# A change to a kernel

A Trainium2 kernel in Tile for eight cores. Each change is traced through the code before it is run; then its result is given, and at the end why.

## The reference

~~~python
import numpy as np
import jax
import jax.numpy as jnp
def _softmax(x, axis=-1):
    return jax.nn.softmax(x, axis=axis)
def _gelu(x):
    return jax.nn.gelu(x, approximate=True)
def _silu(x):
    return jax.nn.silu(x)
def _sigmoid(x):
    return jax.nn.sigmoid(x)
def _layernorm(x, axis=-1, eps=1e-05):
    m = jnp.mean(x, axis=axis, keepdims=True)
    v = jnp.var(x, axis=axis, keepdims=True)
    return (x - m) / jnp.sqrt(v + eps)
def _scatter_add(tgt, idx, src, axis=0):
    return tgt.at[idx].add(src)
def _segment_sum(src, seg, n):
    return jax.ops.segment_sum(src, seg, n)
kernel_name = 'mk_flamingo_gated_d1_seqx_r8_8b3bd0'
def setup_float32(seed: int=0):
    np.random.seed(seed)
    _w = jnp.asarray
    def _rec_inputs():
        import jax
        import jax.numpy as jnp
        _rk = jax.random.key(0)
        x = 7.22e-05 + 1 * jax.random.normal(jax.random.fold_in(_rk, 1), (2, 256, 256), jnp.float32)
        _lenS = 256 - jax.random.randint(jax.random.fold_in(_rk, 7), (2,), 0, max(1, 256 // 4) + 1, jnp.int32)
        _lenS2 = 512 - jax.random.randint(jax.random.fold_in(_rk, 8), (2,), 0, max(1, 512 // 4) + 1, jnp.int32)
        _ctx_512P = jax.random.normal(jax.random.fold_in(_rk, 11), (2, 16, 64), jnp.float32)
        _ctx_512c = jax.random.dirichlet(jax.random.fold_in(_rk, 511), 0.3 * jnp.ones((16,), jnp.float32), (2, 512))
        _ctx_512t = jnp.einsum('bsk,bkd->bsd', _ctx_512c, _ctx_512P)
        _ctx_512t = _ctx_512t * jax.lax.rsqrt(jnp.mean(jnp.square(_ctx_512t)) + 1e-12) * 0.953939
        ctx_512 = -0.000514642 + 1.00011 * (_ctx_512t + 0.3 * jax.random.normal(jax.random.fold_in(_rk, 611), (2, 512, 64), jnp.float32))
        _g = jax.random.normal(jax.random.fold_in(_rk, 9001), (2, 1), jnp.float32)
        _g = jnp.sign(_g) * jnp.maximum(jnp.abs(_g), 1.0) + (_g == 0) * 1.0
        g_xattn = _g[0]
        g_ffn = _g[1]
        return (x, ctx_512, g_xattn, g_ffn)
    x, ctx_512, g_xattn, g_ffn = _rec_inputs()
    def _L0_xattn_setup():
        import jax, jax.numpy as jnp
        import numpy as np
        B, S, H, NH, L = (2, 256, 256, 16, 64)
        HD = H // NH
        key = jax.random.key(0)
        k1, k2, k3, k4, k5 = jax.random.split(key, 5)
        scale = 0.02
        return {'q': jax.random.normal(k1, (B, S, H), dtype=jnp.float32), 'latent_kv': jax.random.normal(k2, (B, S, L), dtype=jnp.float32), 'Wq': jax.random.normal(k3, (H, H), dtype=jnp.float32) * scale, 'Wkv_expand': jax.random.normal(k4, (2 * H, L), dtype=jnp.float32) * scale, 'Wout': jax.random.normal(k5, (H, H), dtype=jnp.float32) * scale}
    _L0_xattn_all = _L0_xattn_setup()
    _L0_xattn_in = {k: v for k, v in _L0_xattn_all.items() if k in ('Wq', 'Wkv_expand', 'Wout')}
    del _L0_xattn_all
    def _L0_ffn_setup():
        import jax, jax.numpy as jnp
        import numpy as np
        TOP_K = 8
        CAPACITY = 128
        key = jax.random.key(0)
        k1, k2, k3, k4 = jax.random.split(key, 4)
        B, S, H, E, I = (2, 128, 256, 64, 96)
        hidden_states = jax.random.normal(k1, (B, S, H), dtype=jnp.float32)
        router_weight = jax.random.normal(k2, (E, H), dtype=jnp.float32) * 0.02
        gate_up_proj = jax.random.normal(k3, (E, H, 2 * I), dtype=jnp.float32) * 0.02
        down_proj = jax.random.normal(k4, (E, I, H), dtype=jnp.float32) * 0.02
        return {'hidden_states': hidden_states, 'router_weight': router_weight, 'gate_up_proj': gate_up_proj, 'down_proj': down_proj}
    _L0_ffn_all = _L0_ffn_setup()
    _L0_ffn_in = {k: v for k, v in _L0_ffn_all.items() if k in ('router_weight', 'gate_up_proj', 'down_proj')}
    del _L0_ffn_all
    return {'x': x, 'ctx_512': ctx_512, 'g_xattn': g_xattn, 'g_ffn': g_ffn, 'L0_xattn_Wq': _L0_xattn_in['Wq'], 'L0_xattn_Wkv_expand': _L0_xattn_in['Wkv_expand'], 'L0_xattn_Wout': _L0_xattn_in['Wout'], 'L0_ffn_router_weight': _L0_ffn_in['router_weight'], 'L0_ffn_gate_up_proj': _L0_ffn_in['gate_up_proj'], 'L0_ffn_down_proj': _L0_ffn_in['down_proj']}
def reference_float32(x, ctx_512, g_xattn, g_ffn, L0_xattn_Wq, L0_xattn_Wkv_expand, L0_xattn_Wout, L0_ffn_router_weight, L0_ffn_gate_up_proj, L0_ffn_down_proj):
    import jax
    import jax.numpy as jnp
    def _L0_xattn_ref(q, latent_kv, Wq, Wkv_expand, Wout):
        import jax, jax.numpy as jnp
        import numpy as np
        B, S, H, NH, L = (2, 256, 256, 16, 64)
        HD = H // NH
        b, sq, _ = q.shape
        sk = latent_kv.shape[1]
        qp = q @ Wq.T
        kv = latent_kv @ Wkv_expand.T
        k, v = jnp.split(kv, 2, axis=-1)
        qh = qp.reshape(b, sq, NH, HD).transpose(0, 2, 1, 3)
        kh = k.reshape(b, sk, NH, HD).transpose(0, 2, 1, 3)
        vh = v.reshape(b, sk, NH, HD).transpose(0, 2, 1, 3)
        inv_sqrt_d = 1.0 / jnp.sqrt(jnp.float32(HD))
        scores = jnp.einsum('bhqd,bhkd->bhqk', qh, kh) * inv_sqrt_d
        causal = jnp.tril(jnp.ones((sq, sk), dtype=bool))
        scores = jnp.where(causal, scores, jnp.finfo(scores.dtype).min)
        attn = jax.nn.softmax(scores, axis=-1)
        out = jnp.einsum('bhqk,bhkd->bhqd', attn, vh)
        out = out.transpose(0, 2, 1, 3).reshape(b, sq, H)
        return out @ Wout.T
    def _L0_ffn_ref(hidden_states, router_weight, gate_up_proj, down_proj):
        import jax, jax.numpy as jnp
        import numpy as np
        TOP_K = 8
        CAPACITY = 128
        B, S, H = hidden_states.shape
        E = router_weight.shape[0]
        K, C = (TOP_K, CAPACITY)
        x = hidden_states.reshape(-1, H)
        logits = x @ router_weight.T
        probs = jax.nn.softmax(logits, axis=-1)
        topw, topi = jax.lax.top_k(probs, K)
        topw = topw / jnp.sum(topw, axis=-1, keepdims=True)
        flat_e = topi.reshape(-1)
        oh = jax.nn.one_hot(flat_e, E, dtype=jnp.int32)
        pos = jnp.take_along_axis(jnp.cumsum(oh, axis=0), flat_e[:, None], axis=1)[:, 0] - 1
        x_rep = jnp.repeat(x, K, axis=0)
        xe = jnp.zeros((E, C, H), x.dtype).at[flat_e, pos].set(x_rep, mode='drop')
        gu = jnp.einsum('ech,ehf->ecf', xe, gate_up_proj)
        g, u = jnp.split(gu, 2, axis=-1)
        h = jax.nn.silu(g) * u
        ye = jnp.einsum('eci,eih->ech', h, down_proj)
        valid = pos < C
        y_flat = jnp.where(valid[:, None], ye[flat_e, jnp.minimum(pos, C - 1)], 0.0)
        y = jnp.sum(y_flat.reshape(-1, K, H) * topw.reshape(-1, K)[..., None], axis=1)
        return y.reshape(B, S, H)
    x = x + jnp.tanh(g_xattn[0]) * _L0_xattn_ref(_layernorm(x, axis=-1), ctx_512, L0_xattn_Wq, L0_xattn_Wkv_expand, L0_xattn_Wout)
    x = x + jnp.tanh(g_ffn[0]) * _L0_ffn_ref(_layernorm(x, axis=-1), L0_ffn_router_weight, L0_ffn_gate_up_proj, L0_ffn_down_proj)
    return x
_drawn_inputs = setup_float32
def setup_float32(seed=0):
    import zlib
    import numpy as np
    out = dict(_drawn_inputs(seed))
    spreads = {}
    factors = {'L0_xattn_Wq': 8.0,
     'L0_xattn_Wkv_expand': 2.689,
     'L0_xattn_Wout': 2.8,
     'L0_ffn_router_weight': 8.0,
     'L0_ffn_gate_up_proj': 8.0,
     'L0_ffn_down_proj': 8.0}
    for name, (base, spread) in spreads.items():
        noise = np.random.default_rng([zlib.crc32(name.encode()), seed]).standard_normal(out[name].shape)
        drawn = base * np.exp(spread * noise) if base else spread * noise
        out[name] = jnp.asarray(drawn.astype(out[name].dtype))
    for name, factor in factors.items():
        out[name] = (out[name] * factor).astype(out[name].dtype)
    return out
def setup_inputs():
    return {k: jnp.asarray(v).astype(jnp.bfloat16) for k, v in setup_float32(0).items()}
def reference(**inputs):
    out = reference_float32(**{k: v.astype(jnp.float32) for k, v in inputs.items()})
    return jax.tree.map(lambda v: v.astype(jnp.bfloat16), out)
~~~

## The kernel

This version passes the check below. Lines that stand in the diff are not repeated here, as marked.

~~~python
# ... lines 1 to 9 stand in the diff
GROUPS = [list(range(8))]
NEG = -1.0e30
def input_shard_spec():
    core = ("core_a", "core_b", "hbm")
    return {
        "x": ("core_a", ("core_b", "hbm"), None),
        "ctx_512": ("core_a", None, None),
        "L0_ffn_gate_up_proj": (core, None, None),
        "L0_ffn_down_proj": (core, None, None),
    }
SELM, THR, HM, T1 = 0, 256, 272, 274
SEL, ESEL, TRI, LOW, T2 = 0, 64, 192, 256, 320
def _tables():
    p = np.arange(128)
    i, c = p % 32, np.arange(128) % 64
    a = np.zeros((128, T1), ml_dtypes.bfloat16)
    for half in range(2):
        a[:, SELM + 128 * half : SELM + 128 * half + 128] = c[None, :] == (32 * half + i)[:, None]
    thr = np.zeros((128, 2, 4), np.float32)
    for half in range(2):
        for b in range(4):
            thr[:, half, b] = 64 * b + 32 * half + i
    a[:, HM:T1] = 0.25 * (((p[:, None] // 16) % 2) == np.arange(2)[None, :])
    a[:, THR:HM] = thr.reshape(128, 8).view(ml_dtypes.bfloat16)
    b = np.zeros((128, T2), ml_dtypes.bfloat16)
    b[:, SEL : SEL + 64] = (p[:, None] % 64) == np.arange(64)[None, :]
    b[:, ESEL : ESEL + 128] = p[:, None] == (p // 16)[None, :]
    q = np.arange(64)
    tok = 4 * (q % 16) + q // 16
    b[0:64, TRI : TRI + 64] = tok[:, None] <= tok[None, :]
    core = np.arange(8)
    b[:, LOW : LOW + 64] = -1.0 * (core[None, :] < core[:, None]).reshape(1, 64)
    return a, b
def kernel(tc, ins, outs):
    nc = tc.nc
    out = outs[0]
    x, ctx = ins["x"], ins["ctx_512"]
    wq, wkv, wo = ins["L0_xattn_Wq"], ins["L0_xattn_Wkv_expand"], ins["L0_xattn_Wout"]
    wr, wgu, wd = ins["L0_ffn_router_weight"], ins["L0_ffn_gate_up_proj"], ins["L0_ffn_down_proj"]
    t1, t2 = _tables()
    tab1_d = nc.inline_tensor(t1, name="tab1")
    tab2_d = nc.inline_tensor(t2, name="tab2")
    with (
# ... lines 53 to 75 stand in the diff
            nc.scalar.dma_start(out=tab1[:], in_=tab1_d[:, :])
            wkv_s = S([128, 4, 64], BF, "wkv_s")
            nc.sync.dma_start(out=wkv_s[:], in_=wkv[:, :].rearrange("(t p) i -> p t i", p=128))
            wq_s = S([128, 2, 256], BF, "wq_s")
            nc.scalar.dma_start(out=wq_s[:], in_=wq[:, :].rearrange("(t p) i -> p t i", p=128))
            ctx_s = S([128, 2, 64], BF, "ctx_s")
            nc.sync.dma_start(out=ctx_s[:], in_=ctx[0, 0:256, :].rearrange("(t p) l -> p t l", p=128))
            gx_s = S([128, 2], BF, "gx_s")
            nc.sync.dma_start(out=gx_s[:, 0:1], in_=ins["g_xattn"][:].partition_broadcast(128))
            nc.sync.dma_start(out=gx_s[:, 1:2], in_=ins["g_ffn"][:].partition_broadcast(128))
            wo_s = S([128, 2, 256], BF, "wo_s")
            nc.sync.dma_start(out=wo_s[:], in_=wo[:, :].rearrange("(t p) i -> p t i", p=128))
            tab2 = S([128, T2], BF, "tab2_s")
            nc.sync.dma_start(out=tab2[:], in_=tab2_d[:, :])
            wr_s = S([64, 256], BF, "wr_s")
            nc.sync.dma_start(out=wr_s[:], in_=wr[:, :])
            wgu_s = S([128, 2, 2, 768], BF, "wgu_s")
            for k in range(2):
                for gu in range(2):
                    nc.sync.dma_start(
                        out=wgu_s[:, k, gu].rearrange("p (e i) -> p e i", e=8),
                        in_=wgu[:, k * 128 : (k + 1) * 128, gu * 96 : gu * 96 + 96].rearrange("e p i -> p e i"),
                    )
            wd_s = S([128, 6, 256], BF, "wd_s")
            nc.sync.dma_start(out=wd_s[:], in_=wd[:, :, :].rearrange("e i h -> (e i) h").rearrange("(p t) h -> p t h", p=128))
            ident = S([128, 128], BF, "ident")
            one = S([128, 128], BF, "one")
            nc.gpsimd.memset(one[:], 1.0)
# ... lines 104 to 118 stand in the diff
            )
            st1 = S([64, 6], F32, "st1")
            nc.vector.bn_stats(st1[:], x_s[:])
            mv1 = S([64, 2], F32, "mv1")
            nc.vector.bn_aggr(mv1[:], st1[:])
            ve1 = S([64, 1], F32, "ve1")
# ... lines 125 to 130 stand in the diff
            nc.gpsimd.tensor_copy(low[:], tab2[0:64, LOW : LOW + 64].rearrange("p (c r) -> p c r", c=8)[:, bass.ds(pid, 1), :].rearrange("p c r -> p (c r)"))
# ... lines 132 to 159 stand in the diff
            nc.vector.tensor_copy(wqT[:, 0], wqT_p[:, 0])
            nc.scalar.copy(wqT[:, 1], wqT_p[:, 1])
            nc.vector.tensor_copy(xnT[:], xnT_p[:])
# ... lines 163 to 176 stand in the diff
                tab1[:, HM : HM + 2].unsqueeze(1).unsqueeze(3).broadcast_to([128, 2, 2, 64]),
# ... lines 178 to 312 stand in the diff
            mv2 = S([64, 2], F32, "mv2")
            nc.vector.bn_aggr(mv2[:], st2[:])
            sd2 = S([64, 1], F32, "sd2")
            nc.scalar.activation(sd2[:], mv2[:, 1:2], ACT.Sqrt, bias=eps[:])
            rstd2 = S([64, 1], F32, "rstd2")
# ... lines 318 to 329 stand in the diff
                    hT[:, hf].rearrange("p k (t j) -> p k t j", t=2),
                    hT_p[:].rearrange("p k (j t) -> p k t j", t=4)[:, :, 2 * hf : 2 * hf + 2, :],
# ... lines 332 to 381 stand in the diff
                ht = sb.tile
                def gate_up(n):
                    hf, i = divmod(n, 6)
                    gu_p = pf.tile([128, 2, 256], F32, name="gu_p", bufs=4)
                    for gu in range(2):
                        for k in range(2):
                            nc.tensor.matmul(
                                gu_p[:, gu, :],
                                wgu_s[:, k, gu, i::6],
                                xh[hf][:, :, k, :].rearrange("p r (t j) -> p t r j", t=2),
                                start=(k == 0),
                                stop=(k == 1),
                            )
                    sg = sb.tile([128, 256], BF, name="sg", bufs=4)
                    nc.scalar.activation(sg[:], gu_p[:, 0, :], ACT.Silu)
                    if n % 2 == 0:
                        hrs[n // 2] = sb.tile([128, 2, 256], BF, name="hr", bufs=6)
                    nc.vector.tensor_tensor(hrs[n // 2][:, n % 2, :], gu_p[:, 1, :], sg[:], ALU.mult)
                def weigh(m):
                    hf = m // 3
                    h = sb.tile([128, 2, 256], BF, name="h", bufs=6)
                    nc.vector.tensor_tensor(
                        h[:], hrs[m][:], wb[:, 256 * hf : 256 * hf + 256].unsqueeze(1).broadcast_to([128, 2, 256]), ALU.mult
                    )
                    hs[m] = h
                yt = [P(f"yt{hf}", [128, 2, 256], F32, "m") for hf in range(2)]
                outv = out.rearrange("b s f -> (b s) f").rearrange("(p t) f -> t p f", t=4)
                def down(t):
                    hf, tt = divmod(t, 2)
                    for i in range(6):
                        nc.tensor.matmul(
                            yt[hf][:, tt, :],
                            hs[3 * hf + i // 2][:, i % 2, tt * 128 : (tt + 1) * 128],
                            wd_s[:, i, :],
                            start=(i == 0),
                            stop=(i == 5),
                        )
                    ys = S([128, 256], BF, f"ys{t}")
                    nc.scalar.copy(ys[:], yt[hf][:, tt, :])
                    send(5 + t, yr[t][:], ys[:], rearrange="R p (S f) -> S p R f")
                def finish(t):
                    z = S([128, 32], F32, f"z{t}")
                    nc.vector.tensor_reduce(z[:], yr[t][:].rearrange("p r f -> p f r"), AX.X, ALU.add)
                    zb = S([128, 32], BF, f"zb{t}")
                    nc.vector.tensor_tensor(zb[:], z[:], x1r[:, t, :], ALU.add)
# ... lines 427 to 432 stand in the diff
                wT = S([64, 64], BF, "wT")
                nc.vector.tensor_copy(wT[:], wT_p[:])
                gate_up(2)
                off = S([64, 8], F32, "off")
                noff = S([64, 1], F32, "noff")
                nc.vector.scalar_tensor_tensor(
                    off[:], tots[:].rearrange("p r c -> p (r c)"), 1.0, low[:], ALU.mult, ALU.mult, accum_out=noff[:]
                )
                cap = S([64, 1], F32, "cap")
# ... lines 442 to 454 stand in the diff
                )
                nc.scalar.copy(wb[:, 0:256], wb_p[:, 0:256])
                nc.scalar.copy(wb[:, 256:512], wb_p[:, 256:512])
                for m in range(3):
                    weigh(m)
                gate_up(8)
                gate_up(9)
                down(0)
                weigh(3)
                gate_up(10)
                gate_up(11)
                down(1)
                weigh(4)
                weigh(5)
                down(2)
                finish(0)
                down(3)
                finish(1)
                finish(2)
                finish(3)
~~~

## The check

Each version is built for the chip and then run in the instruction-level simulator with its race detector on. The run must end, and the outputs must be finite and agree with the reference within bounds. A version can fail by a data race, a semaphore race, a deadlock, NaN or inf, wrong values, a read of memory that it has not written, or a refusal by the build. The simulator fills memory that was never written with NaN and refuses most reads of bytes that still belong to an earlier tile. Tile gives a tile its slot at its first write; tiles of one tag take their slots in the order in which the code first writes them, while other ready work may be reordered; a deadlock over slots is found when the kernel is built.

## Change 1, to the kernel above

~~~diff
--- before.py
+++ after.py
@@ -1,9 +1,11 @@
+from contextlib import ExitStack
 import numpy as np
 import ml_dtypes
 from concourse import mybir
 import concourse.bass as bass
 BF = mybir.dt.bfloat16
 F32 = mybir.dt.float32
+F16 = mybir.dt.float16
 ACT = mybir.ActivationFunctionType
 ALU = mybir.AluOpType
 AX = mybir.AxisListType
@@ -53,23 +55,30 @@
         tc.sbuf_pool(name="sb", bufs=1) as sb,
         tc.psum_pool(name="ps", bufs=1) as ps,
         tc.manual_schedule(),
+        ExitStack() as stack,
     ):
+        pa = stack.enter_context(tc.psum_pool(name="pa", bufs=1))
+        s_p = [pa.tile([128, 2, 2, 256], F32, name=f"s_p{n}") for n in range(2)]
         def S(shape, dt, name):
             return sb.tile(shape, dt, name=name)
         def P(name, shape, dt, tag):
             return ps.tile(shape, dt, name=name, tag=tag, bufs=2)
         xh = [S([128, 8, 2, 32], BF, f"xh{h}") for h in range(2)]
         tots = S([64, 8, 1], F32, "tots")
-        wv = S([128, 8, 64], BF, "wv")
+        wv = S([8, 8, 64], BF, "wv")
         x1r = S([128, 4, 32], BF, "x1r")
         yr = [S([128, 8, 32], BF, f"yr{t}") for t in range(4)]
         fin = [S([128, 8, 32], BF, f"fin{t}") for t in range(4)]
-        shared = [a[:] for a in xh] + [tots[:], wv[0:8], x1r[:]] + [a[:] for a in yr + fin]
-        nc.vector.memset(wv[:], 0.0)
+        shared = [a[:] for a in xh] + [tots[:], wv[:], x1r[:]] + [a[:] for a in yr + fin]
         with tc.collective(replica_groups=GROUPS, shared_outs=shared, sems=13) as cc:
             def send(i, dst, src, **pattern):
                 inc = cc.remote_dma_broadcast_einops(dst, src, remote_sem=cc.sems[i], **pattern)
                 cc.wait_inc(cc.sems[i], inc, acquire=[dst])
+            wm = S([128, 512], BF, "wm")
+            nc.vector.memset(wm[:], 0.0)
+            def warm(dst, n=1, start=False):
+                for _ in range(n):
+                    nc.tensor.matmul(dst, wm[:, 0:128], wm[:, 0 : dst.shape[-1]], start=start, stop=True, skip_group_check=True)
             x_s = S([64, 256], BF, "x_s")
             nc.sync.dma_start(out=x_s[:], in_=x[0, :, :])
             tab1 = S([128, T1], BF, "tab1_s")
@@ -104,15 +113,16 @@
             nc.gpsimd.affine_select(
                 ident[:], one[:], [[-1, 128]], ALU.is_equal, 0.0, base=0, channel_multiplier=1
             )
+            ident16 = S([64, 64], F16, "ident16")
             mhalf = S([64, 1], F32, "mhalf")
             nc.gpsimd.memset(mhalf[:], -0.5)
-            pid = nc.gpsimd.partition_id()
             eps = S([64, 1], F32, "eps")
             nc.gpsimd.memset(eps[:], 1e-5)
             kio = S([128, 256], BF, "kio")
             nc.gpsimd.iota(kio[:], [[1, 256]], base=0, channel_multiplier=0, allow_small_or_imprecise_dtypes=True)
             va = S([128, 2, 8, 33], BF, "va")
             nc.gpsimd.memset(va[:, :, :, 32:33], 1.0)
+            pid = nc.gpsimd.partition_id()
             thr = S([128, 2], F32, "thr")
             nc.gpsimd.tensor_copy(
                 thr[:], tab1[:, THR:HM].bitcast(F32).rearrange("p (h b) -> p h b", h=2)[:, :, bass.ds(pid % 4, 1)].rearrange("p h b -> p (h b)")
@@ -125,6 +135,7 @@
             nc.vector.tensor_scalar(ve1[:], mv1[:, 1:2], 1e-5, None, ALU.add)
             rstd1 = S([64, 1], F32, "rstd1")
             nc.gpsimd.tensor_tensor(rstd1[:], ve1[:], mhalf[:], ALU.pow)
+            nc.gpsimd.tensor_copy(ident16[:], ident[0:64, 0:64])
             om = S([128, 8, 2, 16], BF, "om")
             nc.gpsimd.memset(om[:], 0.0)
             low = S([64, 8], BF, "low")
@@ -132,28 +143,42 @@
             mask = S([128, 2, 256], BF, "mask")
             for half in range(2):
                 nc.vector.tensor_scalar(mask[:, half, :], kio[:], thr[:, half : half + 1], NEG, ALU.is_gt, ALU.mult)
+            warm(s_p[1][:, 1].rearrange("p t k -> p (t k)"), 6, True)
             wkvT_p = P("wkvT_p", [64, 512], BF, "t")
             for t in range(4):
                 nc.tensor.transpose(wkvT_p[:, t * 128 : (t + 1) * 128], wkv_s[:, t, :], ident[:])
-            ctxT_p = P("ctxT_p", [64, 256], BF, "m")
-            for t in range(2):
-                nc.tensor.transpose(ctxT_p[:, t * 128 : (t + 1) * 128], ctx_s[:, t, :], ident[:])
-            wqT_p = P("wqT_p", [128, 2, 256], BF, "t")
-            for k in range(2):
-                for t in range(2):
-                    nc.tensor.transpose(
-                        wqT_p[:, k, t * 128 : (t + 1) * 128], wq_s[:, t, k * 128 : (k + 1) * 128], ident[:]
-                    )
             wkvT = S([64, 512], BF, "wkvT")
             ctxT = S([64, 256], BF, "ctxT")
             wqT = S([128, 2, 256], BF, "wqT")
             xn = S([64, 256], BF, "xn")
             xnT = S([128, 2, 64], BF, "xnT")
             kT = S([128, 2, 256], BF, "kT")
+            qb = S([128, 2, 2, 64], BF, "qb")
+            def add_mask(half):
+                for r in range(4):
+                    rows = slice(32 * r, 32 * r + 32)
+                    nc.tensor.matmul(
+                        s_p[r // 2][:, r % 2],
+                        tab1[rows, SELM + half * 128 : SELM + half * 128 + 128],
+                        mask[rows, half, :].unsqueeze(1).broadcast_to([32, 2, 256]),
+                        start=(half == 0),
+                        stop=False,
+                        skip_group_check=True,
+                    )
             nc.scalar.copy(wkvT[:, 256:512], wkvT_p[:, 256:512])
             nc.vector.tensor_copy(wkvT[:, 0:256], wkvT_p[:, 0:256])
+            ctxT_p = P("ctxT_p", [64, 256], BF, "m")
+            for t in range(2):
+                nc.tensor.transpose(ctxT_p[:, t * 128 : (t + 1) * 128], ctx_s[:, t, :], ident[:])
+            wqT_p = P("wqT_p", [128, 2, 256], BF, "t")
+            for k in range(2):
+                for t in range(2):
+                    nc.tensor.transpose(
+                        wqT_p[:, k, t * 128 : (t + 1) * 128], wq_s[:, t, k * 128 : (k + 1) * 128], ident[:]
+                    )
+            nc.scalar.copy(ctxT[:], ctxT_p[:])
             nc.vector.tensor_scalar(xn[:], x_s[:], mv1[:, 0:1], rstd1[:], ALU.subtract, ALU.mult)
-            nc.scalar.copy(ctxT[:], ctxT_p[:])
+            add_mask(0)
             xnT_p = P("xnT_p", [128, 2, 64], BF, "m")
             for k in range(2):
                 nc.tensor.transpose(xnT_p[:, k, :], xn[:, k * 128 : (k + 1) * 128], ident[0:64, 0:64])
@@ -163,14 +188,19 @@
             kT_p = P("kT_p", [128, 2, 256], F32, "m")
             for t in range(2):
                 nc.tensor.matmul(kT_p[:, t, :], wkvT[:, t * 128 : (t + 1) * 128], ctxT[:], start=True, stop=True)
-            qT_p = P("qT_p", [128, 2, 64], F32, "m")
+            nc.scalar.copy(kT[:, 0], kT_p[:, 0])
+            qT_p = P("qT_p", [128, 2, 64], F32, "t")
             for t in range(2):
                 for k in range(2):
                     nc.tensor.matmul(
                         qT_p[:, t, :], wqT[:, k, t * 128 : (t + 1) * 128], xnT[:, k, :], start=(k == 0), stop=(k == 1)
                     )
-            qb = S([128, 2, 2, 64], BF, "qb")
-            nc.scalar.copy(kT[:, 0], kT_p[:, 0])
+            add_mask(1)
+            v_p = P("v_p", [128, 2, 256], F32, "m")
+            for kt in range(2):
+                nc.tensor.matmul(
+                    v_p[:, kt, :], ctxT[:, kt * 128 : (kt + 1) * 128], wkvT[:, 256:512], start=True, stop=True
+                )
             nc.vector.tensor_tensor(
                 qb[:],
                 qT_p[:].unsqueeze(2).broadcast_to([128, 2, 2, 64]),
@@ -178,135 +208,131 @@
                 ALU.mult,
             )
             nc.scalar.copy(kT[:, 1], kT_p[:, 1])
-            with tc.psum_pool(name="pa", bufs=1) as pa:
-                s_p = [pa.tile([128, 2, 2, 256], F32, name=f"s_p{n}") for n in range(2)]
-                for half in range(2):
-                    for r in range(4):
-                        rows = slice(32 * r, 32 * r + 32)
-                        nc.tensor.matmul(
-                            s_p[r // 2][:, r % 2],
-                            tab1[rows, SELM + half * 128 : SELM + half * 128 + 128],
-                            mask[rows, half, :].unsqueeze(1).broadcast_to([32, 2, 256]),
-                            start=(half == 0),
-                            stop=False,
-                            skip_group_check=True,
-                        )
-                for t in range(2):
-                    for r in range(4):
-                        rows = slice(32 * r, 32 * r + 32)
-                        nc.tensor.matmul(
-                            s_p[r // 2][:, r % 2, t, :],
-                            qb[rows, t, :, :].rearrange("p a q -> p (a q)"),
-                            kT[rows, t, :],
-                            start=False,
-                            stop=(t == 1),
-                            skip_group_check=True,
-                        )
-                tg = S([128, 2], F32, "tg")
-                nc.scalar.activation(tg[:], gx_s[:], ACT.Tanh)
-                v_p = P("v_p", [128, 2, 256], F32, "m")
+            for t in range(2):
+                for r in range(4):
+                    rows = slice(32 * r, 32 * r + 32)
+                    nc.tensor.matmul(
+                        s_p[r // 2][:, r % 2, t, :],
+                        qb[rows, t, :, :].rearrange("p a q -> p (a q)"),
+                        kT[rows, t, :],
+                        start=False,
+                        stop=(t == 1),
+                        skip_group_check=True,
+                    )
+            nc.scalar.copy(va[:, :, :, 0:32], v_p[:].rearrange("p t (a c) -> p t a c", a=8))
+            tg = S([128, 2], F32, "tg")
+            nc.scalar.activation(tg[:], gx_s[:], ACT.Tanh)
+            woT_p = P("woT_p", [128, 2, 256], BF, "t")
+            for t in range(2):
+                for o in range(2):
+                    nc.tensor.transpose(
+                        woT_p[:, t, o * 128 : (o + 1) * 128], wo_s[:, o, t * 128 : (t + 1) * 128], ident[:]
+                    )
+            wrT_p = P("wrT_p", [128, 2, 64], BF, "t")
+            for k in range(2):
+                nc.tensor.transpose(wrT_p[:, k, :], wr_s[:, k * 128 : (k + 1) * 128], ident[0:64, 0:64])
+            nm = S([128, 2, 4], F32, "nm")
+            p_s = S([128, 2, 4, 256], BF, "p_s")
+            woT = S([128, 2, 256], BF, "woT")
+            wrT = S([128, 2, 64], F16, "wrT")
+            pT = S([128, 2, 4, 2, 128], BF, "pT")
+            rc = S([128, 8], F32, "rc")
+            omf = om[:].rearrange("p a b c -> p (a b c)")
+            oT = S([128, 2, 64], BF, "oT")
+            def neg_max(t, r, n):
+                nc.vector.tensor_reduce(
+                    nm[:, t, r : r + n], s_p[r // 2][:, r % 2 : r % 2 + n, t, :], AX.X, ALU.max, negate=True
+                )
+            def exps(t, r):
+                nc.scalar.activation(p_s[:, t, r, :], s_p[r // 2][:, r % 2, t, :], ACT.Exp, bias=nm[:, t, r : r + 1])
+            neg_max(0, 0, 1)
+            neg_max(0, 1, 1)
+            neg_max(0, 2, 2)
+            neg_max(1, 0, 2)
+            neg_max(1, 2, 2)
+            exps(0, 0)
+            exps(0, 1)
+            exps(0, 2)
+            exps(0, 3)
+            exps(1, 0)
+            exps(1, 1)
+            exps(1, 2)
+            exps(1, 3)
+            y_p = P("y_p", [128, 512], F32, "m")
+            dummy = y_p[:, 256:512]
+            warm(dummy, 1, True)
+            nc.tensor.matmul(y_p[0:64, 0:256], ident[0:64, 0:64], x_s[:], start=True, stop=False)
+            warm(dummy)
+            o_p = P("o_p", [128, 8, 33], F32, "m")
+            pT_ps = {}
+            def trans(t, r):
+                if r % 2 == 0:
+                    pT_ps[t, r // 2] = P("pT_p", [128, 2, 2, 128], BF, "t")
+                pT_p = pT_ps[t, r // 2]
+                for kt in range(2):
+                    nc.tensor.transpose(pT_p[:, r % 2, kt, :], p_s[:, t, r, kt * 128 : (kt + 1) * 128], ident[:])
+            def evac(t, r, n=2, eng=None):
+                (eng or nc.vector.tensor_copy)(pT[:, t, r : r + n], pT_ps[t, r // 2][:, r % 2 : r % 2 + n])
+            def values(t, r):
+                pair = 4 * t + r
                 for kt in range(2):
                     nc.tensor.matmul(
-                        v_p[:, kt, :], ctxT[:, kt * 128 : (kt + 1) * 128], wkvT[:, 256:512], start=True, stop=True
-                    )
-                woT_p = P("woT_p", [128, 2, 256], BF, "t")
-                for t in range(2):
-                    for o in range(2):
-                        nc.tensor.transpose(
-                            woT_p[:, t, o * 128 : (o + 1) * 128], wo_s[:, o, t * 128 : (t + 1) * 128], ident[:]
-                        )
-                wrT_p = P("wrT_p", [128, 2, 64], BF, "t")
-                for k in range(2):
-                    nc.tensor.transpose(wrT_p[:, k, :], wr_s[:, k * 128 : (k + 1) * 128], ident[0:64, 0:64])
-                nm = S([128, 2, 4], F32, "nm")
-                p_s = S([128, 2, 4, 256], BF, "p_s")
-                woT = S([128, 2, 256], BF, "woT")
-                wrT = S([128, 2, 64], BF, "wrT")
-                pT = S([128, 2, 4, 2, 128], BF, "pT")
-                rc = S([128, 8], F32, "rc")
-                omf = om[:].rearrange("p a b c -> p (a b c)")
-                oT = S([128, 2, 64], BF, "oT")
-                def neg_max(t, r, n):
-                    nc.vector.tensor_reduce(
-                        nm[:, t, r : r + n], s_p[r // 2][:, r % 2 : r % 2 + n, t, :], AX.X, ALU.max, negate=True
-                    )
-                def exps(t, r):
-                    nc.scalar.activation(p_s[:, t, r, :], s_p[r // 2][:, r % 2, t, :], ACT.Exp, bias=nm[:, t, r : r + 1])
-                neg_max(0, 0, 1)
-                neg_max(0, 1, 1)
-                neg_max(0, 2, 2)
-                nc.vector.tensor_copy(va[:, :, :, 0:32], v_p[:].rearrange("p t (a c) -> p t a c", a=8))
-                exps(0, 0)
-                exps(0, 1)
-                exps(0, 2)
-                exps(0, 3)
-                nc.scalar.activation(woT[:], woT_p[:], ACT.Copy, scale=tg[:, 0:1])
-                nc.scalar.copy(wrT[:], wrT_p[:])
-                y_p = P("y_p", [128, 512], F32, "m")
-                nc.tensor.matmul(y_p[0:64, 0:256], ident[0:64, 0:64], x_s[:], start=True, stop=False)
-                o_p = P("o_p", [128, 8, 33], F32, "m")
-                pT_ps = {}
-                def trans(t, r):
-                    if r % 2 == 0:
-                        pT_ps[t, r // 2] = P("pT_p", [128, 2, 2, 128], BF, "t")
-                    pT_p = pT_ps[t, r // 2]
-                    for kt in range(2):
-                        nc.tensor.transpose(pT_p[:, r % 2, kt, :], p_s[:, t, r, kt * 128 : (kt + 1) * 128], ident[:])
-                def evac(t, r, n=2, eng=None):
-                    (eng or nc.vector.tensor_copy)(pT[:, t, r : r + n], pT_ps[t, r // 2][:, r % 2 : r % 2 + n])
-                def values(t, r):
-                    pair = 4 * t + r
-                    for kt in range(2):
-                        nc.tensor.matmul(
-                            o_p[:, pair, :], pT[:, t, r, kt, :], va[:, kt, pair, :], start=(kt == 0), stop=(kt == 1)
-                        )
-                def norm(t):
-                    a = slice(4 * t, 4 * t + 4)
-                    nc.vector.reciprocal(rc[:, a], o_p[:, a, 32])
-                    for b in range(2):
-                        rows = slice(64 * b, 64 * b + 64)
-                        nc.vector.tensor_tensor(
-                            om[rows, a, b, :],
-                            o_p[rows, a, 16 * b : 16 * b + 16],
-                            rc[rows, a].unsqueeze(2).broadcast_to([64, 4, 16]),
-                            ALU.mult,
-                        )
-                def project(t):
-                    oT_p = P("oT_p", [128, 64], F32, "t")
-                    nc.tensor.matmul(oT_p[:], omf[:, t * 128 : (t + 1) * 128], tab2[:, SEL : SEL + 64], start=True, stop=True)
-                    nc.vector.tensor_copy(oT[:, t, :], oT_p[:])
-                    nc.tensor.matmul(y_p[0:64, 0:256], oT[:, t, :], woT[:, t, :], start=False, stop=(t == 1))
-                neg_max(1, 0, 2)
-                exps(1, 0)
-                exps(1, 1)
-                trans(0, 0)
-                trans(0, 1)
-                evac(0, 0)
-                neg_max(1, 2, 2)
-                exps(1, 2)
-                exps(1, 3)
-                trans(0, 2)
-                trans(0, 3)
-                values(0, 0)
-                values(0, 1)
-                evac(0, 2)
-                trans(1, 0)
-                trans(1, 1)
-                values(0, 2)
-                values(0, 3)
-                evac(1, 0)
-                norm(0)
-                trans(1, 2)
-                values(1, 0)
-                values(1, 1)
-                evac(1, 2, 1)
-                trans(1, 3)
-                evac(1, 3, 1, nc.scalar.copy)
-                values(1, 2)
-                values(1, 3)
-                norm(1)
-                project(0)
-                project(1)
+                        o_p[:, pair, :], pT[:, t, r, kt, :], va[:, kt, pair, :], start=(kt == 0), stop=(kt == 1)
+                    )
+            def norm(t):
+                a = slice(4 * t, 4 * t + 4)
+                nc.vector.reciprocal(rc[:, a], o_p[:, a, 32])
+                for b in range(2):
+                    rows = slice(64 * b, 64 * b + 64)
+                    nc.vector.tensor_tensor(
+                        om[rows, a, b, :],
+                        o_p[rows, a, 16 * b : 16 * b + 16],
+                        rc[rows, a].unsqueeze(2).broadcast_to([64, 4, 16]),
+                        ALU.mult,
+                    )
+            oT_ps = {}
+            def project(t):
+                oT_ps[t] = P("oT_p", [128, 64], F32, "t")
+                nc.tensor.matmul(oT_ps[t][:], omf[:, t * 128 : (t + 1) * 128], tab2[:, SEL : SEL + 64], start=True, stop=True)
+            def output(t):
+                nc.tensor.matmul(y_p[0:64, 0:256], oT[:, t, :], woT[:, t, :], start=False, stop=(t == 1))
+            nc.vector.tensor_scalar(woT[:], woT_p[:], tg[:, 0:1], None, ALU.mult)
+            nc.vector.tensor_copy(wrT[:], wrT_p[:])
+            trans(0, 0)
+            warm(dummy)
+            trans(0, 1)
+            evac(0, 0)
+            warm(dummy, 2)
+            trans(0, 2)
+            warm(dummy)
+            trans(0, 3)
+            values(0, 0)
+            values(0, 1)
+            evac(0, 2)
+            warm(dummy, 2)
+            trans(1, 0)
+            trans(1, 1)
+            evac(1, 0)
+            values(0, 2)
+            values(0, 3)
+            norm(0)
+            warm(dummy)
+            trans(1, 2)
+            evac(1, 2, 1)
+            values(1, 0)
+            values(1, 1)
+            trans(1, 3)
+            evac(1, 3, 1, nc.scalar.copy)
+            values(1, 2)
+            project(0)
+            nc.vector.tensor_copy(oT[:, 0, :], oT_ps[0][:])
+            values(1, 3)
+            norm(1)
+            output(0)
+            project(1)
+            nc.vector.tensor_copy(oT[:, 1, :], oT_ps[1][:])
+            warm(dummy)
+            output(1)
             yx = y_p[0:64, 0:256]
             st2 = S([64, 6], F32, "st2")
             nc.vector.bn_stats(st2[:], yx)
@@ -318,12 +344,15 @@
             nc.vector.reciprocal(rstd2[:], sd2[:])
             x1b = S([64, 256], BF, "x1b")
             nc.scalar.copy(x1b[:], yx)
-            hi = S([64, 256], BF, "hi")
-            hT_p = P("hT_p", [128, 2, 64], BF, "t")
+            scrap = S([64, 1], F32, "scrap")
+            nc.scalar.activation(scrap[:], eps[:], ACT.Exp)
+            hi = S([64, 256], F16, "hi")
+            hT_p = P("hT_p", [128, 2, 64], F16, "t")
+            warm(dummy, 6)
             for k in range(2):
                 ks = slice(k * 128, k * 128 + 128)
                 nc.vector.tensor_scalar(hi[:, ks], y_p[0:64, ks], mv2[:, 0:1], rstd2[:], ALU.subtract, ALU.mult)
-                nc.tensor.transpose(hT_p[:, k, :], hi[:, ks], ident[0:64, 0:64])
+                nc.tensor.transpose(hT_p[:, k, :], hi[:, ks], ident16[:])
             hT = S([128, 2, 2, 32], BF, "hT")
             for hf in range(2):
                 nc.vector.tensor_copy(
@@ -332,50 +361,32 @@
                 )
                 send(hf, xh[hf][:].rearrange("p r k c -> p r (k c)"), hT[:, hf].rearrange("p k c -> p (k c)"), repeat="R p f -> S p R f")
             send(2, x1r[:], x1b[:], rearrange="R (j t) (S f) -> S (R j) t f", sizes={"t": 4, "f": 32})
-            xn32 = S([64, 256], F32, "xn32")
-            nc.vector.tensor_scalar(xn32[:], yx, mv2[:, 0:1], rstd2[:], ALU.subtract, ALU.mult)
-            lo = S([64, 256], BF, "lo")
-            nc.vector.tensor_tensor(lo[:], xn32[:], hi[:], ALU.subtract)
-            loT_p = P("loT_p", [128, 2, 64], BF, "t")
-            for k in range(2):
-                nc.tensor.transpose(loT_p[:, k, :], lo[:, k * 128 : (k + 1) * 128], ident[0:64, 0:64])
-            loT = S([128, 2, 64], BF, "loT")
-            nc.vector.tensor_copy(
-                loT[:].rearrange("p k (t j) -> p k t j", t=4), loT_p[:].rearrange("p k (j t) -> p k t j", t=4)
-            )
-            hTr = S([128, 2, 64], BF, "hTr")
-            nc.scalar.copy(hTr[:].rearrange("p k (h c) -> p h k c", h=2), hT[:])
-            lg_p = P("lg_p", [64, 64], F32, "m")
+            hTr = S([128, 2, 64], F16, "hTr")
+            nc.scalar.copy(hTr[:].rearrange("p k (t j) -> p k t j", t=4), hT_p[:].rearrange("p k (j t) -> p k t j", t=4))
+            warm(dummy, 3)
+            lg_p = P("lg_p", [64, 64], F32, "t")
             for k in range(2):
                 nc.tensor.matmul(lg_p[:], hTr[:, k, :], wrT[:, k, :], start=(k == 0), stop=(k == 1))
+            warm(dummy, 6)
             top = S([64, 8], F32, "top")
             nc.vector.max(top[:], lg_p[:])
             ntop = S([64, 1], F32, "ntop")
-            nc.vector.tensor_scalar(ntop[:], top[:, 0:1], -0.5, None, ALU.mult)
+            nc.vector.tensor_scalar(ntop[:], top[:, 0:1], -1.0, None, ALU.mult)
+            ex = S([64, 64], F32, "ex")
+            nc.scalar.activation(ex[:], lg_p[:], ACT.Exp, bias=ntop[:])
             lr = S([64, 64], F32, "lr")
             nc.vector.match_replace(lr[:], top[:], lg_p[:], -3.0e38)
-            th = S([64, 64], F32, "th")
-            nc.scalar.activation(th[:], lg_p[:], ACT.Tanh, bias=ntop[:], scale=0.5)
             m01 = S([64, 64], BF, "m01")
             nc.vector.tensor_scalar(m01[:], lr[:], -1.0e38, None, ALU.is_le)
-            cT_p = P("cT_p", [64, 64], F32, "t")
-            nc.tensor.matmul(cT_p[:], m01[:], tab2[0:64, TRI : TRI + 64], start=True, stop=True)
-            den = S([64, 64], F32, "den")
-            nc.vector.tensor_scalar(den[:], th[:], -1.0, 1.0, ALU.mult, ALU.add)
-            tot = S([64, 1], F32, "tot")
-            nc.vector.tensor_copy(tot[:], cT_p[:, 63:64])
-            send(3, tots[:], tot[:], repeat="R p f -> S p R f")
-            rden = S([64, 64], F32, "rden")
-            nc.vector.reciprocal(rden[:], den[:])
-            nmr = S([64, 64], F32, "nmr")
-            nc.vector.scalar_tensor_tensor(nmr[:], th[:], 1.0, m01[:], ALU.add, ALU.mult)
             wun = S([64, 64], F32, "wun")
             ws = S([64, 1], F32, "ws")
-            nc.vector.scalar_tensor_tensor(wun[:], nmr[:], 1.0, rden[:], ALU.mult, ALU.mult, accum_out=ws[:])
+            nc.vector.scalar_tensor_tensor(wun[:], ex[:], 1.0, m01[:], ALU.mult, ALU.mult, accum_out=ws[:])
             wrc = S([64, 1], F32, "wrc")
             nc.vector.reciprocal(wrc[:], ws[:])
             wt = S([64, 64], BF, "wt")
             nc.vector.tensor_scalar(wt[:], wun[:], wrc[:], tg[0:64, 1:2], ALU.mult, ALU.mult)
+            tot = S([64, 1], F32, "tot")
+            stack.close()
             with tc.psum_pool(name="pf", bufs=1, reuse_waits="tile") as pf:
                 wb = S([128, 512], BF, "wb")
                 hrs, hs = {}, {}
@@ -427,6 +438,10 @@
                     send(9 + t, fin[t][:], zb[:], repeat="R p f -> S p R f")
                     nc.sync.dma_start(out=outv[t], in_=fin[t][:].rearrange("p r f -> p (r f)"))
                 gate_up(0)
+                cT_p = P("cT_p", [64, 64], F32, "t")
+                nc.tensor.matmul(cT_p[:], m01[:], tab2[0:64, TRI : TRI + 64], start=True, stop=True)
+                nc.vector.tensor_copy(tot[:], cT_p[:, 63:64])
+                send(3, tots[:], tot[:], repeat="R p f -> S p R f")
                 gate_up(1)
                 wT_p = P("wT_p", [64, 64], BF, "t")
                 nc.tensor.transpose(wT_p[:], wt[:], ident[0:64, 0:64])
@@ -442,13 +457,13 @@
                 nc.vector.tensor_scalar(cap[:], noff[:], 128.5, None, ALU.add)
                 wk = S([64, 64], BF, "wk")
                 nc.vector.scalar_tensor_tensor(wk[:], cT_p[:], cap[:], wT[:], ALU.is_le, ALU.mult)
-                send(4, wv[0:8], wk[:], rearrange="R (S a) c -> S a R c")
+                send(4, wv[:], wk[:], rearrange="R (S a) c -> S a R c")
                 for n in range(3, 8):
                     gate_up(n)
                 wb_p = P("wb_p", [128, 512], F32, "t")
                 nc.tensor.matmul(
                     wb_p[:],
-                    tab2[:, ESEL : ESEL + 128],
+                    tab2[0:8, ESEL : ESEL + 128],
                     wv[:].rearrange("a r (t j) -> a t r j", t=4),
                     start=True,
                     stop=True,
~~~

### Trace

1. Hunks in order.
   - Imports add `ExitStack` and `F16`.
   - `pa` and `s_p` open before the collective. `wv` shrinks to [8,8,64] and loses its memset. `wm` and `warm` are new.
   - On GpSimd, `ident16` is new and `pid` moves later.
   - `warm` into `s_p[1][:,1]`; `ctxT_p`/`wqT_p` transposes move; `add_mask` splits in two; `qT_p` goes to tag "t"; `v_p` moves up.
   - The attention block is re-ordered, with zero matmuls into `y_p[:,256:512]`.
   - `hi`, `hT_p`, `hTr` and `wrT` become F16; `lo`/`loT` go; `lg_p` goes to tag "t"; tanh weights become exp weights.
   - `stack.close()`; `cT_p`, `tot` and `send(3)` move behind `gate_up(0)`; the `wb_p` matmul has K=8.

2. PSUM space. Tags "t" and "m" with `bufs=2` take 4 banks. Each `s_p` tile is 2·2·256·4 = 4096 bytes, two banks, so `pa` takes 4, for 8 in all. `gu_p` is 2048 bytes with `bufs=4`, 4 banks, and `pf` opens after `stack.close()`. At that point `pa` is the last opened of the printed PSUM pools, so 8 banks are never exceeded. Whether the collective context minds a pool closed inside it is not printed.

3. Do tag "t" slots free in program order?
   - `wkvT_p` 0, `wqT_p` 1; `qT_p` 0 follows both `wkvT` copies.
   - `woT_p` 1 follows the `wqT` copies; `wrT_p` 0 follows the `qb` multiply.
   - First `pT_p` 1 follows `woT` on VectorE, written just before `trans(0, 0)`; the second, 0, follows the `wrT` copy.
   - Third, 1, follows `evac(0, 0)`; fourth, 0, follows `evac(0, 2)`.
   - `oT_p` 1 follows `evac(1, 0)`. The next, 0, follows `evac(1, 2, 1)` and the ScalarE `evac(1, 3, 1)`.
   - `hT_p` 1 and `lg_p` 0 follow the two `oT` copies.
   - `cT_p` 1 follows the `hT` and `hTr` readers; `wT_p` 0 follows max, match_replace and exp on `lg_p`; `wb_p` 0 follows the `wT` copy.

   Every releasing reader is written earlier, so no slot cycle appears.

4. Tag "m": `ctxT_p` 0, `xnT_p` 1, `kT_p` 0, `v_p` 1, `y_p` 0, `o_p` 1, `yt0` 1, `yt1` 0. `v_p` follows the `xnT` copy. `y_p`'s first write, `warm(dummy, 1, True)`, follows both `kT` copies. `o_p` follows the ScalarE `va` copy. `yt0` is first written in `down(0)`, long after the last `warm(dummy, 6)`. All close.

5. Does the first `warm` damage the scores? Its destination is 2·256 = 512 fp32, exactly one bank, and `wm[:, 0:512]` has that many columns. Six zero products with start=True precede `add_mask(0)`, whose r=3 matmul has `start=(half == 0)` true and overwrites the bank. `add_mask(1)` and the scores use start=False with the bits set. Row groups r = 0..3 go to four different banks, so row tiles do not share one.

6. Does `warm(dummy)` break the open sum in `y_p`? The opening warm has start=True and comes before the identity matmul. The Trainium skill's PSUM page states that a first-flag matmul clears bits over the whole bank on the quadrants written. The identity matmul, rows 0:64, clears quadrants 0 and 1 and sets columns 0..255. Each later warm has start=False: on columns 256..511 it overwrites zero where bits are clear and adds zero elsewhere. Columns 0..255 keep their bits, so `output(0)` and `output(1)` add. `skip_group_check=True` covers the warms; how the checker treats a stop inside an open group is not shown.

7. Bank conflicts on `y_p`. `warm(dummy, 6)` stands between the `x1b` read and the `hi` reads in one bank. All go through the same tile `y_p`, and Tile orders accesses by two engines to the same bank of one tensor. Neighbouring warm (K=128) and identity (K=64) writes share array rows 0..63 on one in-order TensorE queue; they are not disjoint row tiles.

8. Attention order. `values(0, 2)` and `values(0, 3)` precede `norm(0)`. `values(1, 0)` writes the same `o_p` bank and waits for `norm(0)`, which needs nothing later. Pairs run kt=0 then kt=1 consecutively, so each start flag meets only closed groups. `trans(1, 3)` writes the bank that `evac(1, 2, 1)` reads, within one tile. `project(0)` follows `norm(0)`, covering `om` columns 0..127; `project(1)` follows `norm(1)`. The middle trip is consistent.

9. Moved names. `pid` is assigned before `thr` and `low`. `ident16` is copied from `ident` after the affine_select and before the `hi` transposes. `mask` is written before `add_mask(0)`. `tg` is computed on ScalarE before the `woT` scaling on VectorE, where only `woT_p` is in PSUM. `va` columns 0..31 come from ScalarE and column 32 from the memset.

10. F16 path. The transpose has F16 input, identity and output, matching the rule that a transpose writes its input dtype. `hTr` maps (j t) to (t j) with t=4, column 16t+j. The old route through `hT`, column 32h+16t'+j with t=2h+t', gives the same column. `lg_p` multiplies F16 by F16. The removed `loT` fed no shown matmul, so F16 only sharpens the logits. Router weights near 0.16 and normalised activations of a few units fit F16.

11. Weights. The old form was (1+th)/(1−th) with th = tanh((l−max)/2), which is exp(l−max). The new one uses exp with bias −max directly, then the mask, sum and reciprocal. Equal, and the exponent is at most 0, so no overflow. `scrap` reads the initialised `eps` and nobody reads it.

12. `wv` with K=8. `send(4, ...)` fills a=8, R=8, c=64, the whole tile. The deleted memset had served rows 8..127, which `tab2[0:8, ...]` no longer touches. ESEL is p == m//16, whose values for m<128 are 0..7, so eight rows suffice. There is no unwritten read, and both operands start at partition 0.

13. Moved `send(3)`. PE runs `gate_up(0)`, waiting on `xh[0]` from every core's `send(0)`, issued before any core's `gate_up(0)`. The `cT_p` matmul, `tot` copy and `send(3)` follow, and `off` reads `tots` only after `gate_up(2)`. Send order 0,1,2,3,4 and one semaphore each are unchanged, so no cross-core cycle arises.

14. Weighing. No fault followed from a step. The riskiest new access is the zero matmul in the bank of the open `y_p` sum, closed by `start=False` after the identity matmul's start. What remains is the behaviour around group checks and the pool closed inside the collective. The forecast is a pass.

Verdict before the run: it passes the check (chance of passing: 83 in 100).

### Result

The version passed the check.

## Why change 1 passed

A near version gave wrong values:

~~~text
AssertionError: relative error 1.182887e+00 > 2e-2
assert 1.1828867725076255 < 0.02
~~~

From that version to this one:

~~~diff
--- before.py
+++ after.py
@@ -77,7 +77,7 @@
             wm = S([128, 512], BF, "wm")
             nc.vector.memset(wm[:], 0.0)
-            def warm(dst, n=1):
+            def warm(dst, n=1, start=False):
                 for _ in range(n):
-                    nc.tensor.matmul(dst, wm[:, 0:128], wm[:, 0 : dst.shape[-1]], start=True, stop=True, skip_group_check=True)
+                    nc.tensor.matmul(dst, wm[:, 0:128], wm[:, 0 : dst.shape[-1]], start=start, stop=True, skip_group_check=True)
             x_s = S([64, 256], BF, "x_s")
             nc.sync.dma_start(out=x_s[:], in_=x[0, :, :])
@@ -144,5 +144,5 @@
             for half in range(2):
                 nc.vector.tensor_scalar(mask[:, half, :], kio[:], thr[:, half : half + 1], NEG, ALU.is_gt, ALU.mult)
-            warm(s_p[1][:, 1].rearrange("p t k -> p (t k)"), 6)
+            warm(s_p[1][:, 1].rearrange("p t k -> p (t k)"), 6, True)
             wkvT_p = P("wkvT_p", [64, 512], BF, "t")
             for t in range(4):
@@ -260,7 +260,8 @@
             exps(1, 3)
             y_p = P("y_p", [128, 512], F32, "m")
+            dummy = y_p[:, 256:512]
+            warm(dummy, 1, True)
             nc.tensor.matmul(y_p[0:64, 0:256], ident[0:64, 0:64], x_s[:], start=True, stop=False)
-            dummy = y_p[:, 256:512]
-            warm(dummy, 2)
+            warm(dummy)
             o_p = P("o_p", [128, 8, 33], F32, "m")
             pT_ps = {}
~~~

The change most easily breaks in the open sum in `y_p`. `nc.tensor.matmul(y_p[0:64, 0:256], ident[0:64, 0:64], x_s[:], start=True, stop=False)` puts x there, `output(0)` and `output(1)` add to it with `start=False`, and zero matmuls land between them in columns 256 to 511 of the same bank.

The rule is the Trainium skill's (PSUM): a matmul with the first flag clears the written-bits over the whole 2 KiB bank in the quadrants it writes, and a later matmul without the flag overwrites where the bit is clear. The passing code runs `warm(dummy, 1, True)` ahead of the identity matmul. Every later warm takes the default `start=False` and leaves the bits of columns 0 to 255 set.

The near version had `start=True` inside `warm` and issued `warm(dummy, 2)` after the identity matmul. Its bits were cleared, so `output(0)` overwrote x. The `warm(dummy)` before `output(1)` cleared them again, so `output(1)` overwrote that. Only the second projection half was left, with no x. That fits finite values and the message's `relative error 1.182887e+00`; the message itself names no buffer.

The trace in hindsight. The forecast was right. Step 6 decided it: it named the whole-bank clear, put the only starting warm before the identity matmul, and found the later ones at `start=False`. The near run confirms that this is the dangerous place. Recounted: the two pools total 8 banks, no slot cycle appears on tags "t" and "m", and column 16t+j agrees with the old order. Steps 2 and 6 left open the pool closed inside the collective and a stop flag inside an open group; the pass settles both for the build and the simulator only.

To carry over. When filler matmuls are added to a PSUM bank that holds an open accumulation, check the start flag of each one issued between the group's first and last matmul, even if its columns are disjoint: on trn2 one first flag clears the bits of the whole bank in the quadrants written.
